# Two graph-attention layers followed by an edge-conditioned message convolution

A Trainium2 kernel in Tile, and a series of changes to it. Each change is traced through the code, then its result is given.

The kernel normalises node features block by block, multiplies them by the extended weights in the five-step generator `features`, and writes the first attention table to DRAM with `write_table`. While that runs, it locates each node block's range in the sorted `dst` list, loads edge windows by DMA, and raises flags for a general fallback path. Attention and the later convolution gather table rows by indirect DMA, build one-hot matrices on VectorE, and scatter messages with TensorE matmuls into PSUM. Tile derives data and slot waits from the order in which the code accesses each tile. `keep` additionally holds the wrapped instructions in program order.

## The inputs

The reference program's inputs, by name, type and shape:

~~~text
x: float32 [6250, 128]
src: int32 [200000]
dst: int32 [200000]
edge_attr_4: float32 [200000, 4]
edge_attr_8: float32 [200000, 8]
L0_gnn_W1: float32 [128, 64]
L0_gnn_al1: float32 [4, 16]
L0_gnn_ar1: float32 [4, 16]
L0_gnn_b1: float32 [64]
L0_gnn_W2: float32 [64, 128]
L0_gnn_al2: float32 [1, 128]
L0_gnn_ar2: float32 [1, 128]
L0_gnn_b2: float32 [128]
L1_gnn_W_lin0_feat: float32 [32, 32]
L1_gnn_W_lin1_feat: float32 [32, 32]
L1_gnn_W_lin0_self: float32 [32, 32]
L1_gnn_W_lin1_self: float32 [32, 32]
L1_gnn_W_mlp1: float32 [8, 64]
L1_gnn_W_mlp2: float32 [64, 64]
L1_gnn_W_tp: float32 [4, 64, 32]
L1_gnn_Wf0: float32 [64, 32]
L1_gnn_Wf1: float32 [64, 32]
~~~

## The kernel

This version passes the check below. Parts that the changes do not touch are left out, as marked.

~~~python
import math
from collections import deque
from contextlib import ExitStack
import concourse.bass as bass
import concourse.tile as tile
from concourse import mybir
from concourse.bass import ds
from concourse.masks import make_identity
from concourse._compat import with_exitstack
F32 = mybir.dt.float32
BF16 = mybir.dt.bfloat16
F32R = mybir.dt.float32r
I32 = mybir.dt.int32
I16 = mybir.dt.int16
AF = mybir.ActivationFunctionType
OP = mybir.AluOpType
AX = mybir.AxisListType
SP = mybir.EngineType.SP
PSUM = bass.MemoryType.PSUM
DRAM = bass.MemoryType.DRAM
P = 128
SB = 8
GROUPS = ((0, 8), (8, 8), (16, 8), (24, 8), (32, 2))
K = 34
CAP = P * K
W = 2
WCAP = 128
WSEG = 160
WSTEP = 16
HS = 7
CT, LT = 24, 40
AHEAD = 4
DENSE1, LAG_D, AFTER, AFTER_D = 16, 4, 3, 20
GP, GK, GSB = 125, 16, 4
SEG = 40
FAR = 1.0e30
STEEP = 2.0 ** 60
SPREAD = 60.0
SLOPE = 0.2
EPS = 1e-5
@with_exitstack
def gnn_kernel(ctx: ExitStack, tc: tile.TileContext, x, src, dst, attr4, attr8,
# ... lines 43 to 46 left out
    N, D = x.shape
    E = src.shape[0]
    NB = -(-N // P)
    FULL = N // P
    REST = N - FULL * P
    HD = W1.shape[1]
    H1, DH = al1.shape
    HID, MUL = Wtp.shape[1], Wtp.shape[2]
    NRAD = attr8.shape[1]
    NCHUNK = E // (GP * GK)
    assert NCHUNK * GP * GK == E and E >= CAP and E % (GP * SEG) == 0
    assert D == P and D == 4 * MUL and 2 * HID == P
    ROWT = E // GP
    NPR = SB // 2
    WB = P // W
    NSW = NB * WB
    NC = -(-NSW // P)
    NKEY = NB * W
    NQ = 4
    QN = P // NQ
    WQ, WBANK = WB // NQ, 4
    assert W == 2 and WCAP == P and WQ % WBANK == 0 and WBANK * NKEY <= 512
    NROW = runs.shape[0]
    assert NROW == (E - WCAP) // WSTEP + 1
    NT = src_t.shape[1]
    NCH = -(-NT // CT)
    assert NB % HS == 0 and ROWT % WSEG == 0 and REST and HD == P // 2 and (E - WCAP) % WSTEP == 0
    const = ctx.enter_context(tc.tile_pool(name="const", bufs=1))
    dram = ctx.enter_context(tc.tile_pool(name="dram", bufs=1, space=DRAM))
    work = ctx.enter_context(tc.tile_pool(name="work", bufs=2))
    ps_acc = ctx.enter_context(tc.tile_pool(name="ps_acc", bufs=1, space=PSUM))
    ps_one = ExitStack()
    ps_sm = ps_one.enter_context(tc.tile_pool(name="ps_sm", bufs=2, space=PSUM))
    ps_pre = ExitStack()
    ps_bank = ps_pre.enter_context(tc.tile_pool(name="ps_bank", bufs=2, space=PSUM))
    keep = tc.keep_in_program_order
    def big():
        return ps_big.tile([P, 8, P], F32, tag="big", name="big")
    def small():
        return ps_sm.tile([P, 512], F32, tag="small", name="small")
    def quad():
        return small().rearrange("p (j c) -> p j c", j=4)
    def bank():
        return ps_bank.tile([P, 512], F32, tag="small" if ps_bank is ps_sm else "bank", name="bank")
    def whole():
        return ps_acc.tile([P, 512], F32, tag="acc", name="whole")
    ident = const.tile([P, P], F32, name="ident")
    make_identity(nc, ident)
    slot = slot_s = const.tile([P, P], F32, name="slot")
    nc.gpsimd.iota(slot, pattern=[[1, P]], base=0, channel_multiplier=0,
                   allow_small_or_imprecise_dtypes=True)
    starts = const.tile([P, NB + 1], F32, name="starts")
    nc.gpsimd.iota(starts, pattern=[[P, NB + 1]], base=0, channel_multiplier=0,
                   allow_small_or_imprecise_dtypes=True)
    own = const.tile([P, 1], F32, name="own")
    nc.gpsimd.iota(own, pattern=[[0, 1]], base=0, channel_multiplier=1,
                   allow_small_or_imprecise_dtypes=True)
    own_start = const.tile([P, 1], F32, name="own_start")
    nc.gpsimd.iota(own_start, pattern=[[0, 1]], base=0, channel_multiplier=P,
                   allow_small_or_imprecise_dtypes=True)
    own_w = const.tile([P, NC], F32, name="own_w")
    nc.gpsimd.iota(own_w, pattern=[[W * P, NC]], base=0, channel_multiplier=W,
                   allow_small_or_imprecise_dtypes=True)
    ones = const.tile([P, 1], F32, name="ones")
    nc.vector.memset(ones, 1.0)
    eps = const.tile([P, 1], F32, name="eps")
    nc.vector.memset(eps, EPS)
    def load_x():
        nc.vector.memset(xt[:, FULL, :], 0.0)
        for b in range(0, FULL, 8):
            n = min(8, FULL - b)
            (nc.scalar, nc.sync)[b // 8 % 2].dma_start(
                xt[:, b:b + n, :], x[b * P:(b + n) * P, :].rearrange("(b p) f -> p b f", p=P))
        nc.scalar.dma_start(xt[:REST, FULL, :], x[FULL * P:, :])
    mid = ctx.enter_context(tc.tile_pool(name="mid", bufs=1))
    gen = ctx.enter_context(tc.tile_pool(name="gen", bufs=1))
    one = ExitStack()
    pool = one.enter_context(tc.tile_pool(name="att1", bufs=1))
    seek = ExitStack()
    pre = seek.enter_context(tc.tile_pool(name="pre1", bufs=1))
    xt = pre.tile([P, NB, D], F32, name="xt0")
    find = seek.enter_context(tc.tile_pool(name="find", bufs=1))
    di = find.tile([GP, ROWT + 1], I32, name="di")
    nc.vector.memset(di[:, ROWT:], NB * P)
    rows = dst.rearrange("(p t) -> p t", p=GP)
    nc.sync.dma_start(di[:, :ROWT], rows)
    nc.sync.dma_start(di[:GP - 1, ROWT:], rows[1:, :1])
    def load_weights(*pairs):
        tiles = []
        for name, w in pairs:
            tiles.append(const.tile(list(w.shape), F32, name=name))
            nc.sync.dma_start(tiles[-1], w)
        return tiles
    w1_sb = const.tile([D, HD], F32, name="w1_sb")
    nc.scalar.dma_start(w1_sb, W1)
    a1_sb = const.tile([HD, 2 * H1], F32, name="a1_sb")
    nc.scalar.dma_start(a1_sb, a1_w)
    load_x()
    first_i = const.tile([1, NB], I32, name="first_i")
    over = const.tile([1, NB], F32, name="over")
    falls_at_all = const.tile([1, NB], F32, name="falls_at_all")
    n_edges = const.tile([1, NB], F32, name="n_edges")
    wfirst = const.tile([P, NC], I32, name="wfirst")
    wstarts = find.tile([GP, NC * P], I16, name="wstarts")
    nc.gpsimd.iota(wstarts, pattern=[[W, NC * P]], base=0, channel_multiplier=0,
                   allow_small_or_imprecise_dtypes=True)
    ones_b = find.tile([GP, 1], BF16, name="ones_b")
    nc.vector.memset(ones_b, 1.0)
    df = find.tile([GP, ROWT + 1], F32, name="df")
    dlow = dram.tile([E], BF16, name="dlow")
    wseg = pool.tile([P, NC], F32, name="wseg")
    wseg_i = pool.tile([P, NC], I32, name="wseg_i")
    NSEG = ROWT // WSEG
    ps_seek = ps_pre.enter_context(tc.tile_pool(name="ps_seek", bufs=1, space=PSUM))
    pcount = ps_seek.tile([P, 512], F32, name="pcount")
    def segments(i0, i1):
        for i in range(i0, i1):
            below = find.tile([GP, NC * P], BF16, name="belowc", bufs=2)
            keep(nc.vector.tensor_scalar(below, wstarts, df[:, i * WSEG:i * WSEG + 1], None, op0=OP.is_gt))
            for c in range(NC):
                keep(nc.tensor.matmul(pcount[:, c:c + 1], below[:, c * P:(c + 1) * P], ones_b, start=i + c == 0,
                                      stop=i == NSEG - 1 and c == NC - 1))
    def window_segments():
        keep(nc.vector.tensor_scalar(wseg, pcount[:, :NC], -1.0, 0.0, op0=OP.add, op1=OP.max))
        keep(nc.vector.tensor_copy(wseg_i, wseg))
    NQS = NC // 5
    assert NC % NQS == 0
    wparts = {}
    wfound = pool.tile([P, NC], F32, name="wfound")
    def fetch_parts(q):
        part = find.tile([P, NQS, WSEG], I32, name="wpart_i", bufs=2)
        for j in range(NQS):
            nc.gpsimd.indirect_dma_start(
                out=part[:, j, :], out_offset=None, in_=dst.rearrange("(s t) -> s t", t=WSEG),
                in_offset=bass.IndirectOffsetOnAxis(ap=wseg_i[:, q * NQS + j:q * NQS + j + 1], axis=0))
        wparts[q] = part
    def count_parts(q):
        less = find.tile([P, NQS, WSEG], F32, name="wpart")
        cs = slice(q * NQS, (q + 1) * NQS)
        keep(nc.vector.tensor_tensor(less, wparts.pop(q), own_w[:, cs, None].to_broadcast([P, NQS, WSEG]), op=OP.is_lt))
        keep(nc.vector.tensor_reduce(wfound[:, cs], less, axis=AX.X, op=OP.add))
    def window_rows():
        keep(nc.vector.scalar_tensor_tensor(wfound, wseg, float(WSEG), wfound, op0=OP.mult, op1=OP.add))
        keep(nc.vector.tensor_scalar(wfound, wfound, float(E - WCAP), None, op0=OP.min))
        keep(nc.vector.tensor_copy(wfirst, wfound))
        keep(nc.vector.tensor_scalar(wfirst, wfirst, WSTEP.bit_length() - 1, None, op0=OP.logical_shift_right))
    NS = ROWT // SEG
    nbelow = find.tile([GP, NB + 1], F32, name="nbelow")
    seg = find.tile([NB + 1, 1], F32, name="seg")
    found = find.tile([NB + 1, 2], F32, name="found")
    part_i = find.tile([NB + 1, SEG], I32, name="part_i")
    def block_segments():
        below = find.tile([GP, NB + 1, NS], F32, name="below")
        keep(nc.vector.tensor_tensor(below, df[:, 0:ROWT:SEG][:, None, :].to_broadcast([GP, NB + 1, NS]),
                                     starts[:GP, :, None].to_broadcast([GP, NB + 1, NS]), op=OP.is_lt))
        keep(nc.vector.tensor_reduce(nbelow, below, axis=AX.X, op=OP.add))
        ps = small()
        keep(nc.tensor.matmul(ps[:NB + 1, 0:1], nbelow, ones[:GP], start=True, stop=True))
        keep(nc.vector.tensor_scalar(seg, ps[:NB + 1, 0:1], -1.0, 0.0, op0=OP.add, op1=OP.max))
        seg_i = find.tile([NB + 1, 1], I32, name="seg_i")
        keep(nc.vector.tensor_copy(seg_i, seg))
        nc.gpsimd.indirect_dma_start(
            out=part_i, out_offset=None, in_=dst.rearrange("(s t) -> s t", t=SEG),
            in_offset=bass.IndirectOffsetOnAxis(ap=seg_i[:, 0:1], axis=0))
    def block_firsts():
        part = find.tile([NB + 1, SEG], F32, name="part")
        keep(nc.vector.tensor_copy(part, part_i))
        keep(nc.vector.tensor_scalar(part, part, own_start[:NB + 1], None, op0=OP.is_lt))
        keep(nc.vector.tensor_reduce(found[:, 1:2], part, axis=AX.X, op=OP.add))
        keep(nc.vector.scalar_tensor_tensor(found[:, 0:1], seg, float(SEG), found[:, 1:2], op0=OP.mult, op1=OP.add))
        pr = small()
        keep(nc.tensor.matmul(pr[:1, :NB + 1], found[:, 0:1], ident[:NB + 1, :NB + 1], start=True, stop=True))
        ends = find.tile([1, NB + 1], F32, name="ends")
        keep(nc.vector.tensor_copy(ends, pr[:1, :NB + 1]))
        first = find.tile([1, NB], F32, name="first")
        keep(nc.vector.tensor_scalar(first, ends[:, :NB], float(E - CAP), None, op0=OP.min))
        keep(nc.vector.tensor_copy(first_i, first))
        keep(nc.vector.tensor_sub(over, ends[:, 1:], first))
        keep(nc.vector.tensor_scalar(over, over, float(CAP), None, op0=OP.is_gt))
        keep(nc.vector.tensor_sub(n_edges, ends[:, 1:], ends[:, :NB]))
    def find_falls():
        falls = find.tile([GP, ROWT], F32, name="falls")
        keep(nc.vector.tensor_tensor(falls, df[:, :ROWT], df[:, 1:], op=OP.is_gt))
        fall = find.tile([GP, 1], F32, name="fall")
        keep(nc.vector.tensor_reduce(fall, falls, axis=AX.X, op=OP.max))
        ps = small()
        keep(nc.tensor.matmul(ps[:1, :NB], ones[:GP], fall.to_broadcast([GP, NB]), start=True, stop=True))
        keep(nc.vector.tensor_scalar(falls_at_all, ps[:1, :NB], 0.5, None, op0=OP.is_gt))
        keep(nc.vector.tensor_tensor(over, over, falls_at_all, op=OP.max))
    def low_parts():
        low_i = find.tile([GP, ROWT], I32, name="low_i")
        keep(nc.vector.tensor_scalar(low_i, di[:, :ROWT], P - 1, None, op0=OP.bitwise_and))
        low = find.tile([GP, ROWT], BF16, name="low")
        keep(nc.scalar.copy(low, low_i))
        nc.sync.dma_start(dlow.rearrange("(p t) -> p t", p=GP), low)
    LONG = HS * 4 * P
    def window_start(b):
        return nc.values_load(
            first_i[0:1, b:b + 1], engines=[SP], min_val=0, max_val=E - CAP,
            skip_runtime_bounds_check_because="first is clamped to this range where it is computed")
    srcw = pool.tile([P, NB, K], I32, name="srcw")
    dstw = pool.tile([P, NB, K], F32, name="dstw")
    raw_dst = {}
    def load_window(b):
        r = window_start(b)
        nc.sync.dma_start(srcw[:, b, :], src[ds(r, CAP)].rearrange("(p k) -> p k", p=P))
        raw_dst[b] = work.tile([P, K], I32, name="dsti", bufs=AHEAD)
        nc.sync.dma_start(raw_dst[b], dst[ds(r, CAP)].rearrange("(p k) -> p k", p=P))
    def shift_window(b):
        keep(nc.vector.tensor_scalar(dstw[:, b, :], raw_dst.pop(b), -float(b * P), None, op0=OP.add))
    def norm_stats(mv, b):
        st = work.tile([P, 6], F32, name="bnst")
        keep(nc.vector.bn_stats(st, xt[:, b, :]))
        keep(nc.vector.bn_aggr(mv, st))
    def norm_coefs(pool, b0, n, mv=None):
        if mv is None:
            mv = pool.tile([P, n, 2], F32, name=f"mv{n}")
            for j in range(n):
                norm_stats(mv[:, j, :], b0 + j)
        sd = pool.tile([P, n], F32, name=f"sd{n}")
        nc.scalar.activation(sd, mv[:, :, 1], AF.Sqrt, bias=eps)
        scale = pool.tile([P, n], F32, name=f"scale{n}")
        nc.vector.reciprocal(scale, sd)
        bias = pool.tile([P, n], F32, name=f"bias{n}")
        nc.vector.scalar_tensor_tensor(bias, mv[:, :, 0], -1.0, scale, op0=OP.mult, op1=OP.mult)
        return scale, bias
    def transposed(srcs, rows, evict):
        ps = bank().rearrange("p (j c) -> p j c", j=4)
        for j, s in enumerate(srcs):
            nc.tensor.transpose(ps[:rows, j, :], s, ident)
        t = work.tile([P, 4, P], F32, name="transp")
        evict(t[:rows, :len(srcs), :], ps[:rows, :len(srcs), :])
        return t
    def gather(G, table, idx, n):
        for c in range(n):
            nc.gpsimd.indirect_dma_start(
                out=G[:, c, :], out_offset=None, in_=table,
                in_offset=bass.IndirectOffsetOnAxis(ap=idx[:, c:c + 1], axis=0))
    def one_hot(dl, n, oh):
        nc.vector.tensor_tensor(oh[:, :n, :], slot[:, None, :].to_broadcast([P, n, P]),
                                dl[:, :, None].to_broadcast([P, n, P]), op=OP.is_equal)
        return oh
    def halve(ms, m):
        nc.scalar.copy(ms[0], m)
        nc.vector.tensor_tensor(ms[1], m, ms[0], op=OP.subtract)
    def split3(pool, out, x, shape):
        r = pool.tile(shape, F32, name="rest")
        nc.vector.tensor_copy(out[..., 0], x)
        nc.vector.tensor_tensor(r, x, out[..., 0], op=OP.subtract)
        nc.vector.tensor_copy(out[..., 1], r)
        nc.vector.tensor_tensor(out[..., 2], r, out[..., 1], op=OP.subtract)
    def load_low(b):
        t = aw.tile([P, CAP], BF16, name="oht")
        nc.sync.dma_start(t, dlow[ds(window_start(b), CAP)].partition_broadcast(P))
        return t
    def node_hot(t):
        nc.vector.tensor_scalar(t, t, own, None, op0=OP.is_equal)
        return t.rearrange("n (p k) -> n k p", k=K)
    def attend(G, dl, n, oht, pq, H, acc_of, start, stop):
        oh = one_hot(dl, n, aw.tile([P, SB, P], F32R, name="ohr", bufs=3))
        pe = ps_pe.tile([P, 512], F32, tag="pe", name="pe")
        for c in range(n):
            nc.tensor.matmul(pe[:, c * 6 * H:(c + 1) * 6 * H], oht[:, c, :], pq, start=True, stop=True)
        w = aw.tile([P, SB, 2 * H], F32, name=f"w{H}")
# ... lines 311 to 313 left out
        m = aw.tile([P, SB, HD + H], F32, name=f"msg{H}")
# ... lines 315 to 319 left out
        ms = aw.tile([P, SB, 2, HD + H], F32R, name="halves")
        halve([ms[:, :n, j, :] for j in range(2)], m[:, :n, :])
        def scatter():
            acc = acc_of()
            for c in range(n):
                nc.tensor.matmul(acc, oh[:, c, :], ms[:, c].rearrange("e s f -> e (s f)"),
                                 start=start and c == 0, stop=stop and c == n - 1)
        return scatter
    def attend_general(G, dl, n, erc, H, acc, start, stop):
        oh = one_hot(dl, n, gen.tile([P, GSB, P], F32, name="ohg"))
# ... lines 330 to 332 left out
        oht = gen.tile([P, GSB, P], F32, name="ohtg")
# ... lines 334 to 338 left out
        z = gen.tile([P, GSB, H], F32, name=f"zg{H}")
# ... lines 340 to 343 left out
        m = gen.tile([P, GSB, HD + H], F32, name=f"msgg{H}")
# ... lines 345 to 351 left out
    def node_max(G, dl, n, H, most):
        oh = one_hot(dl, n, gen.tile([P, GSB, P], F32, name="ohg"))
        for c in range(n):
            v = gen.tile([P, H, P], F32, name=f"v{H}")
# ... lines 356 to 361 left out
            mx = gen.tile([P, H], F32, name=f"mx{H}")
            nc.vector.tensor_reduce(mx, pv[:, :H, :], axis=AX.X, op=OP.max)
            nc.vector.tensor_tensor(most, most, mx, op=OP.max)
    def load_chunk(i):
        si = work.tile([P, GK], I32, name="si")
        di = work.tile([P, GK], I32, name="dgi")
        nc.vector.memset(si, 0)
        nc.vector.memset(di, NB * P)
        nc.sync.dma_start(si[:GP, :], src[ds(i * (GP * GK), GP * GK)].rearrange("(p k) -> p k", p=GP))
        nc.sync.dma_start(di[:GP, :], dst[ds(i * (GP * GK), GP * GK)].rearrange("(p k) -> p k", p=GP))
        return si, di
    def flag_of(ap):
        return nc.values_load(ap, min_val=0, max_val=1,
                              skip_runtime_bounds_check_because="flags are 0 or 1")
    def widely(pool, el):
        ext = pool.tile([P, 2], F32, name="ext")
# ... lines 378 to 382 left out
        far = pool.tile([2, 1], F32, name="far")
# ... lines 384 to 386 left out
        wide = pool.tile([1, 1], F32, name="wide")
# ... lines 388 to 390 left out
    def node_factors(out, er, H):
        nc.vector.tensor_scalar(out[..., :H], er, 0.0, 1.0 - SLOPE, op0=OP.min, op1=OP.mult)
        nc.vector.tensor_scalar(out[..., H:], er, 0.0, SLOPE - 1.0, op0=OP.max, op1=OP.mult)
        nc.scalar.activation(out, out, AF.Exp)
    def once_more(pool, gath, table, R, er, H, again, some, each, then):
        erg = pool.tile([P, 2 * H], F32, name="erg")
        most = pool.tile([P, H], F32, name="most")
        tot = pool.tile([P, HD + H], F32, name="tot")
        base = pool.tile([P, 1], F32, name="base")
        def chunk(i, s0, si, di):
            dl = work.tile([P, GK], F32, name="dl")
            nc.vector.tensor_scalar(dl, di, base, None, op0=OP.subtract)
            for s in range(0, GK, GSB):
                G = gath.tile([P, GSB, R], F32, tag="Gg", name="Gg", bufs=2)
                gather(G, table, si[:, s:s + GSB], GSB)
                s0(G, dl[:, s:s + GSB], s)
        with tc.If(flag_of(some[0:1, 0:1]) > 0):
            with tc.For_i(0, NB, 1) as b:
                with tc.If(flag_of(again[0:1, ds(b, 1)]) > 0):
# ... lines 410 to 419 left out
                    with tc.For_i(0, NCHUNK, 1) as i:
                        si, di = load_chunk(i)
                        acc = ps_acc.tile([P, HD + H], F32, tag="acc", name="accg")
# ... lines 423 to 427 left out
    def flags(pool, *why):
        flag = pool.tile([1, NB + 1], F32, name="flag")
        nc.vector.tensor_copy(flag[:, :NB], why[0])
        for w in why[1:]:
            nc.vector.tensor_tensor(flag[:, :NB], flag[:, :NB], w, op=OP.max)
        nc.vector.tensor_reduce(flag[:, NB:], flag[:, :NB], axis=AX.X, op=OP.max)
        flag_i = pool.tile([1, NB + 1], I32, name="flag_i")
        nc.vector.tensor_copy(flag_i, flag)
        return flag_i[:, :NB], flag_i[:, NB:]
    def shares(fin, g, acc, n, H):
        inv = fin.tile([P, 4, H], F32, name=f"inv{H}")
        nc.vector.tensor_scalar(inv[:, :n], acc[:, :, HD:], 1e-30, None, op0=OP.max)
        nc.vector.reciprocal(inv[:, :n], inv[:, :n])
        d = HD // H
        nc.vector.tensor_tensor(g.rearrange("p n (h d) -> p n h d", h=H),
                                acc[:, :, :HD].rearrange("p n (h d) -> p n h d", h=H),
                                inv[:, :n, :, None].to_broadcast([P, n, H, d]), op=OP.mult)
    def rows_of(table, b0, n):
        return table[b0 * P:(b0 + n) * P, :].rearrange("(b p) f -> p b f", p=P)
    ext1 = const.tile([D, HD + 2 * H1], F32, name="ext1")
# ... lines 448 to 454 left out
    table1 = dram.tile([NB * P, R1], F32, name="table1")
    table2 = dram.tile([NB * P, R2], F32, name="table2")
    table3 = dram.tile([NB * P, D], F32, name="table3")
    xtd = dram.tile([NB * P, D], F32, name="xtd")
    counts = [dram.tile([NQ, P, NB * QN], BF16, name=f"counts{b}") for b in range(NB)]
    rhs2d = dram.tile([P, NB, 2, C2], BF16, name="rhs2d")
    er2 = mid.tile([P, NB, 1], F32, name="er2")
    el2 = mid.tile([P, NB, 1], F32, name="el2")
    sel2 = mid.tile([P, NB, 1], F32, name="sel2")
    pq2 = mid.tile([P, NB, 2], F32, name="pq2")
    slot_k = pool.tile([P, P, 2], BF16, name="slot_k")
    nc.gpsimd.iota(slot_k, pattern=[[1, P], [0, 2]], base=0, channel_multiplier=0,
                   allow_small_or_imprecise_dtypes=True)
    slot_b = pool.tile([P, P], BF16, name="slot_b")
    nc.gpsimd.iota(slot_b, pattern=[[1, P]], base=0, channel_multiplier=0,
                   allow_small_or_imprecise_dtypes=True)
    pq3 = pool.tile([P, NB, 2 * H1, 3], BF16, name="pq3")
    er1 = pool.tile([P, NB, H1], F32, name="er1")
    t1 = pre.tile([P, NB, R1], F32, name="t1")
    el = pre.tile([P, NB, H1], F32, name="el")
    def coefs(b0, n, mv):
        sd = pre.tile([P, n], F32, name=f"sd{b0}")
        keep(nc.scalar.activation(sd, mv[:, :, 1], AF.Sqrt, bias=eps))
        yield
        scale = pre.tile([P, n], F32, name=f"scale{b0}")
        keep(nc.vector.reciprocal(scale, sd))
        bias = pre.tile([P, n], F32, name=f"bias{b0}")
# ... lines 482 to 484 left out
    def stats(i):
        b0, n = 8 * i, 8 if i < NB // 8 - 1 else NB - 8 * i
        mv = pre.tile([P, n, 2], F32, name=f"mv{i}")
        for j in range(n):
            norm_stats(mv[:, j, :], b0 + j)
        c = coefs(b0, n, mv)
        next(c)
        return c
    co = {}
    w = HD + 2 * H1
    def features(b0):
        bs = range(b0, min(b0 + 4, NB))
        hs = []
        for b in bs:
            h = pre.tile([P, D], F32, name="hp", bufs=8)
# ... lines 500 to 506 left out
        ht = work.tile([P, 4, P], F32, name="transp")
# ... lines 508 to 510 left out
        for j in range(len(bs)):
            keep(nc.tensor.matmul(ps[:, j * w:(j + 1) * w], ht[:, j, :], ext1, start=True, stop=True))
        yield
        ps = ps[:, :len(bs) * w].rearrange("p (b f) -> p b f", f=w)
        keep(nc.scalar.copy(t1[:, b0:b0 + len(bs), :HD + H1], ps[:, :, :HD + H1]))
        keep(nc.vector.tensor_copy(er1[:, b0:b0 + len(bs), :], ps[:, :, HD + H1:]))
        yield
    def write_table(b0, b1):
        c = slice(b0, b1)
        keep(nc.vector.tensor_scalar(el[:, c], t1[:, c, HD:HD + H1], SPREAD, -SPREAD, op0=OP.min, op1=OP.max))
        keep(nc.scalar.activation(t1[:, c, HD + H1:HD + 2 * H1], el[:, c], AF.Exp))
        keep(nc.scalar.activation(t1[:, c, HD + 2 * H1:], el[:, c], AF.Exp, scale=SLOPE))
        nc.sync.dma_start(rows_of(table1, b0, b1 - b0), t1[:, c])
    gens = [features(b0) for b0 in range(0, NB, 4)]
    def through(k):
        for d in range(5):
            if 0 <= k - d < len(gens):
                next(gens[k - d])
    c0 = stats(0)
    keep(nc.vector.tensor_copy(df, di))
    deque(c0, 0)
    c1 = stats(1)
# ... lines 533 to 562 left out
    through(9)
    write_table(0, 24)
# ... lines 565 to 571 left out
    through(13)
    write_table(24, 40)
    through(14)
    through(15)
    through(16)
    write_table(40, NB)
    pq = pool.tile([P, NB, 2 * H1], F32, name="pq")
    node_factors(pq, er1, H1)
# ... lines 580 to 583 left out
    sel1 = pool.tile([P, NB, H1], F32, name="sel1")
    nc.vector.tensor_scalar(sel1, t1[:, :, HD:HD + H1], STEEP, None, op0=OP.mult)
    wide1 = widely(pool, t1[:, :, HD:HD + H1])
    find_falls()
    w2_sb, a2_sb = load_weights(("w2_sb", W2), ("a2_sb", a2_w))
    pw = small()
    keep(nc.tensor.transpose(pw[:D, :HD], w2_sb, ident[:HD, :HD]))
    w2t = work.tile([D, HD], F32, name="w2t")
    keep(nc.vector.tensor_copy(w2t, pw[:D, :HD]))
    ps = small()
    keep(nc.tensor.matmul(ps[:HD, :2], w2t, a2_sb, start=True, stop=True))
    ext2 = const.tile([HD, 2], F32, name="ext2")
    keep(nc.vector.tensor_copy(ext2, ps[:HD, :2]))
    seek.close()
    fin = one.enter_context(tc.tile_pool(name="fin1", bufs=1))
    aw = one.enter_context(tc.tile_pool(name="aw", bufs=2))
    ps_pre.close()
    ps_bank = ps_sm
    ps_pe = ps_one.enter_context(tc.tile_pool(name="ps_pe", bufs=1, space=PSUM))
    ps_dn = ps_one.enter_context(tc.tile_pool(name="ps_dn", bufs=1, space=PSUM))
    slots = ps_one.enter_context(tc.tile_pool(name="ps_slots", bufs=1, space=PSUM)).tile([P, 512], F32, name="slots")
# ... lines 605 to 608 left out
    b1_sb = const.tile([P, HD], F32, name="b1_sb")
    nc.scalar.dma_start(b1_sb, bass.AP(tensor=b1.tensor, offset=b1.offset, ap=[[0, P], [1, HD]]))
    b2_sb = const.tile([P, D], F32, name="b2_sb")
    nc.scalar.dma_start(b2_sb, bass.AP(tensor=b2.tensor, offset=b2.offset, ap=[[0, P], [1, D]]))
    lin, wm1_sb, wm2_sb, wtp_sb, wf_sb = load_weights(
        ("lin", lin_w), ("wm1_sb", wm1_w), ("wm2_sb", wm2_w), ("wtp_sb", wtp_w), ("wf_sb", wf_w))
    keep(nc.vector.tensor_scalar(wtp_sb[:, 0:3, :], wtp_sb[:, 0:3, :], 1.0 / math.sqrt(HID), None, op0=OP.mult))
    keep(nc.vector.tensor_scalar(wtp_sb[:, 3, :], wtp_sb[:, 3, :], 1.0 / math.sqrt(3.0 * HID), None, op0=OP.mult))
    NG = NB - DENSE1
    dn = one.enter_context(tc.tile_pool(name="dn", bufs=2))
    C1 = 3 * (DH + 1)
    HW = 4 * C1 + 1
    rhs1 = [dram.tile([P, NB, HW], BF16, name=f"rhs1{q}") for q in range(H1 // 2)]
    deg1 = pool.tile([P, DENSE1], F32, name="deg1")
    def fill_rhs1(b0, n):
        t = dn.tile([P, HS, R1], F32, tag="some", name="t1c", bufs=1)
        nc.sync.dma_start(t[:, :n], rows_of(table1, b0, n))
        for q in range(H1 // 2):
            x = dn.tile([P, HS, 2, 2, DH + 1], F32, name="x1", bufs=1)
# ... lines 628 to 635 left out
            r = dn.tile([P, HS, HW], BF16, name="rc")
# ... lines 637 to 645 left out
    cut = one.enter_context(tc.tile_pool(name="cut", bufs=1))
    fetched = {}
    def fetch_run(c):
        run = cut.tile([P, 2, WCAP], I32, name="run", bufs=2)
        nc.gpsimd.indirect_dma_start(
            out=run.rearrange("p j t -> p (j t)"), out_offset=None, in_=runs.rearrange("n j t -> n (j t)"),
            in_offset=bass.IndirectOffsetOnAxis(ap=wfirst[:, c:c + 1], axis=0))
        fetched[c] = run
    def cut_windows(c):
        run = fetched.pop(c)
        si, di = run[:, 0, :], run[:, 1, :]
        hi = cut.tile([P, WCAP], I32, name="hi")
        nc.vector.tensor_scalar(hi, si, 7, None, op0=OP.logical_shift_right)
        key = cut.tile([P, WCAP], F32, name="key")
        far = cut.tile([P, WCAP], F32, name="far")
        nc.vector.tensor_scalar(key, di, own_w[:, c:c + 1], None, op0=OP.subtract)
        nc.vector.scalar_tensor_tensor(far, key, -1.0, key, op0=OP.add, op1=OP.mult)
        nc.vector.scalar_tensor_tensor(key, hi, float(W), key, op0=OP.mult, op1=OP.add)
        nc.vector.scalar_tensor_tensor(key, far, 1e4, key, op0=OP.mult, op1=OP.add)
        nc.vector.tensor_scalar(hi, si, P - 1, None, op0=OP.bitwise_and)
# ... lines 666 to 671 left out
        t = cut.tile([P, 2, P], BF16, name="turned", bufs=2)
        nc.scalar.copy(t[:, :, :m], ps[:, :2, :m])
        return t
    gath = one.enter_context(tc.tile_pool(name="gath", bufs=6))
    build = one.enter_context(tc.tile_pool(name="build", bufs=2))
    written = set()
    def count(b, quarter):
        t = tables[b * WB // P]
        sw = (b * WB + quarter * WQ) % P
        lo, ky = [build.tile([P, WQ // 2, m, 2], BF16, name=name, bufs=3)
# ... lines 682 to 688 left out
        def add():
            ca = build.tile([P, NB, QN], BF16, name="ca")
# ... lines 691 to 701 left out
    def finish1(b0, n, acc):
        g = fin.tile([P, 4, HD], F32, name="g1")
        shares(fin, g[:, :n], acc, n, H1)
        nc.vector.tensor_tensor(g[:, :n], g[:, :n], b1_sb[:, None, :].to_broadcast([P, n, HD]), op=OP.add)
        e = fin.tile([P, 4, HD], F32, name="e1")
# ... lines 707 to 709 left out
        h = fin.tile([P, 4, R2], F32, name="h2", bufs=2)
# ... lines 711 to 723 left out
        x = fin.tile([P, 4, 2, R2], F32, name="x2")
        el = fin.tile([P, 4, 1], F32, name="elc")
# ... lines 726 to 730 left out
        rr = fin.tile([P, 4, 2, C2], BF16, name="rr", bufs=2)
# ... lines 732 to 738 left out
    over1 = pool.tile([1, NB], F32, name="over1")
    nc.vector.tensor_copy(over1, over)
    def miscounted(pool, deg, edges, n):
        many = pool.tile([P, n], F32, name=f"many{n}")
# ... lines 743 to 746 left out
        miss = pool.tile([1, n], F32, name=f"miss{n}")
# ... lines 748 to 751 left out
    HH = H1 // 2 * C1
    assert DENSE1 % 4 == 0
    def dense1():
        def load(b0, q, h0):
            assert all((b0 + k, quarter) in written for k in range(4) for quarter in range(NQ))
            ct = dn.tile([P, 4, NQ, HS, QN], BF16, name="ctc")
# ... lines 758 to 761 left out
            r = dn.tile([P, HS, HW], BF16, name="rc")
# ... lines 763 to 766 left out
        for b0, q in passes:
            if q == 0:
                total = fin.tile([P, 4, HD + H1], F32, name="sumsd")
            ahead = load(b0, q, 0)
            erb = dn.tile([P, 2, 4 * P], F32, name="erb", bufs=1)
# ... lines 772 to 779 left out
            for h0 in range(0, NB, HS):
# ... lines 781 to 783 left out
                for j in range(2):
                    up = pool.tile([P, LONG], BF16, tag="row", name="up1", bufs=3)[:, :HS * 4 * P].rearrange(
# ... lines 786 to 791 left out
                    def add(h0=h0, j=j, r=r, ct=ct, up=up, sums=sums):
                        if h0 + j == 0:
                            sums["ups"] = [ps_dn.tile([P, 4 * P], F32, tag=f"up{k}", name=f"up{k}") for k in range(2)]
                            sums["every"] = ps_dn.tile([P, 4 * P], F32, tag="every", name="every")
# ... lines 796 to 805 left out
            def end(b0=b0, q=q, sums=sums, total=total):
                some = dn.tile([HH + 1, 3, 4 * P], F32, name="some", bufs=1)
# ... lines 808 to 810 left out
                s2 = dn.tile([P, 4, 2, DH + 1], F32, name="s2", bufs=1)
                v = dn.tile([P, 4, 2, 2, DH + 1], F32, name="v1", bufs=1)
# ... lines 813 to 848 left out
    def step(new):
        while late:
            late.popleft()()
        late.extend(new)
    def counting(cb, quarter):
        c = chunks.index(cb * WB // P) + 1
        if quarter == 0 and c < NC and chunks[c] not in tables:
            tables[chunks[c]] = cut_windows(chunks[c])
            if c + 1 < NC:
                fetch_run(chunks[c + 1])
        return [count(cb, quarter)]
    def attending(b, s, n, oht):
        G = gath.tile([P, SB, R1], F32, tag="G", name="G")
        gather(G, table1, srcw[:, b, s:s + n], n)
        def acc_of():
            if s == 0:
                kept1["acc"] = whole()[:, :2 * (HD + H1)]
            return kept1["acc"]
        def end():
            if b % 4 == 0:
                kept1["sums"] = fin.tile([P, 4, HD + H1], F32, name="sums1", bufs=2)
            acc, sums = kept1["acc"], kept1["sums"]
            nc.scalar.copy(sums[:, b % 4, :], acc[:, :HD + H1])
            nc.vector.tensor_add(sums[:, b % 4, :], sums[:, b % 4, :], acc[:, HD + H1:])
            if b % 4 == 3 or b == NG - 1:
                finish1(b // 4 * 4, b % 4 + 1, sums[:, :b % 4 + 1, :])
# ... lines 875 to 923 left out
    ps_big = ps_two.enter_context(tc.tile_pool(name="ps_big", bufs=2, space=PSUM))
    ps_sm = ps_two.enter_context(tc.tile_pool(name="ps_sm2", bufs=2, space=PSUM))
    ps_bank = ps_two.enter_context(tc.tile_pool(name="ps_bank2", bufs=1, space=PSUM))
    xt = ctx.enter_context(tc.tile_pool(name="xt", bufs=1)).tile([P, NB, D], F32, name="xt")
    tiles = ctx.enter_context(tc.tile_pool(name="tiles", bufs=1))
    srcc = tiles.tile([P, NT], I32, name="srcc")
    dstc = tiles.tile([P, NT], F32, name="dstc")
    base_i = tiles.tile([1, NCH], I32, name="base_i")
    shift = tiles.tile([P, NCH], F32, name="shift")
    again3 = tiles.tile([1, 1], I32, name="again3")
    def load_tiles(pool):
# ... lines 935 to 937 left out
        firsts = pool.tile([1, NCH + 1], F32, name="firsts")
# ... lines 939 to 941 left out
        bd = pool.tile([1, 2, NCH], F32, name="bd")
# ... lines 943 to 947 left out
        bad = pool.tile([1, 1], F32, name="bad")
# ... lines 949 to 956 left out
        bases = pool.tile([P, NCH], F32, name="bases")
# ... lines 958 to 965 left out
    def load_inputs():
        load_x()
        nc.gpsimd.tensor_tensor(xt, xt, b2_sb[:, None, :].to_broadcast([P, NB, D]), op=OP.add)
    with tc.tile_pool(name="att2", bufs=1) as pool, tc.tile_pool(name="dense", bufs=2) as dense, \
            tc.tile_pool(name="fin2", bufs=1) as fin:
        rhs2 = pool.tile([P, NB, 2, C2], BF16, name="rhs2")
        acc2 = pool.tile([P, NB, R2], F32, name="acc2")
        deg = pool.tile([P, NB], F32, name="deg")
        def finish2(b0, n):
            bs = slice(b0, b0 + n)
            g = fin.tile([P, 4, HD], F32, name="g2")
# ... lines 977 to 985 left out
            t3 = fin.tile([P, 4, D], F32, name="t3")
            for j0 in range(0, n, 2):
# ... lines 988 to 990 left out
                for j in js:
                    h = work.tile([P, D], F32, name="h", bufs=4)
# ... lines 993 to 1019 left out
        for b0 in range(0, NB, 2):
            n = min(2, NB - b0)
            ct = dense.tile([P, 2, NQ, NB, QN], BF16, name="ct")
# ... lines 1023 to 1029 left out
            erb = dense.tile([P, 2 * P], F32, name="erb")
# ... lines 1031 to 1039 left out
            for h0 in range(0, NB, HS):
                ramp = dense.tile([P, HS, 2 * P], BF16, name="ramp")
                up = dense.tile([P, HS, 2 * P], BF16, name="up")
                down = dense.tile([P, HS, 2 * P], BF16, name="down")
# ... lines 1044 to 1057 left out
            parts = dense.tile([P, 2, 2, R2], F32, name="parts")
# ... lines 1059 to 1074 left out
        def all2():
            load_inputs()
            for b0 in range(0, NB, 4):
                deque(finish2(b0, min(4, NB - b0)), 0)
        def keep2(b, tot):
            nc.vector.tensor_copy(acc2[:, ds(b, 1), :], tot)
        once_more(pool, dense, table2, R2, er2, 1, again, some, keep2, all2)
    cw = ctx.enter_context(tc.tile_pool(name="cw", bufs=2))
    ps_two.close()
    ps_big = ctx.enter_context(tc.tile_pool(name="ps_big3", bufs=2, space=PSUM))
    ps_kept = ctx.enter_context(tc.tile_pool(name="ps_kept", bufs=1, space=PSUM))
    kept = ps_kept.tile([P, 4 * P], F32, name="kept")
    slot = kept[:, :P]
    nc.vector.tensor_copy(slot, slot_s)
    wo_sb = cw.tile([4 * MUL, 2, D], F32, name="wo_sb", bufs=1)
# ... lines 1090 to 1093 left out
    def hidden(n, a8t):
# ... lines 1095 to 1097 left out
        for j, (w, size) in enumerate(((wm1_sb[:rows], NRAD), (wm2_sb, HID))):
            ph = ps_kept.tile([P, 4 * P], F32, tag="layer", name="layer")[:, :npr * P]
            keep(nc.tensor.matmul(ph, w, x[:, :npr * P], start=True, stop=True))
            yield
            x = cw.tile([2 * HID, NPR * P], F32, name=f"hid{j}")
            keep(nc.scalar.activation(x[:, :npr * P], ph, AF.Gelu_apprx_tanh, scale=1.0 / math.sqrt(size)))
            yield
        yield x
    def weigh(n, hid, pw):
        for j in range(min(n, NPR)):
            for c in range(j, n, NPR):
                half = slice(c // NPR * HID, (c // NPR + 1) * HID)
                keep(nc.tensor.matmul(pw[:, c, :], hid[half, j * P:(j + 1) * P],
                           wtp_sb[half].rearrange("x p u -> x (p u)"), start=True, stop=True))
        return pw
    def scaled(G, n, a0):
        g0 = cw.tile([P, SB, D], F32, name="g0")
        for c in range(n):
            keep(nc.scalar.activation(g0[:, c], G[:, c, :], AF.Copy, scale=a0[:, c, :]))
        return g0
    def messages(G, g0, n, a1, pw, then, between):
        w = pw[:, :n, :].rearrange("e c (p u) -> e c p u", p=4)
        ms = cw.tile([P, SB, 2, 2, 4, MUL], F32R, name="halves")
# ... lines 1121 to 1123 left out
        dot = cw.tile([P, SB, 3, MUL], F32, name="dot", bufs=1)
        keep(nc.vector.tensor_tensor(dot[:, :n], e1, a1[:, :, :, None].to_broadcast(s4), op=OP.mult))
        dot1 = cw.tile([P, SB, MUL], F32, name="dot1", bufs=1)
        keep(nc.vector.tensor_reduce(dot1[:, :n], dot[:, :n].rearrange("e c i u -> e c u i"), axis=AX.X, op=OP.add))
        w1 = cw.tile([P, SB, MUL], F32, name="w1", bufs=1)
        keep(nc.vector.tensor_tensor(w1[:, :n], w[:, :, 1, :], e0, op=OP.mult))
        parts = [slice(c, min(c + NPR, n)) for c in range(0, n, NPR)]
        def second(cs):
            k = cs.stop - cs.start
            m = ps_kept.tile([P, NPR, 4 * MUL], F32, tag="mess", name="mess")[:, :k].rearrange(
                "e c (p u) -> e c p u", p=4)
            keep(nc.vector.tensor_tensor(m[:, :, 0, :], w[:, cs, 3, :], dot1[:, cs], op=OP.mult))
            keep(nc.vector.tensor_tensor(m[:, :, 1:, :], w[:, cs, 2, :][:, :, None, :].to_broadcast([P, k, 3, MUL]),
                                    g0[:, cs, MUL:].rearrange("e c (i u) -> e c i u", i=3), op=OP.mult))
            return m
        def residual(cs, m):
            keep(nc.vector.tensor_tensor(ms[:, cs, 1, 1], m, ms[:, cs, 0, 1], op=OP.subtract))
# ... lines 1141 to 1155 left out
    def one_hot3(dl, n, oh):
        keep(nc.vector.tensor_tensor(oh[:, :n, :], slot[:, None, :].to_broadcast([P, n, P]),
                          dl[:, :, None].to_broadcast([P, n, P]), op=OP.is_equal))
        return oh
    def scatter(ms, oh, cs, sink):
        for c in cs:
            acc, start, stop = sink(c)
            keep(nc.tensor.matmul(acc, oh[:, c, :], ms[:, c].rearrange("e s h i u -> e (s h i u)"), start=start, stop=stop))
    def finish3(parts, xb, to):
# ... lines 1165 to 1168 left out
        at = cw.tile([P, 2, D], F32, name="at")
# ... lines 1170 to 1174 left out
        o = cw.tile([P, D], F32, name="o", bufs=1)
# ... lines 1176 to 1178 left out
    with tc.tile_pool(name="conv", bufs=1) as pool, tc.tile_pool(name="gath3", bufs=6) as gath:
        def first_node(c):
            return nc.values_load(base_i[0:1, c:c + 1], engines=[SP], min_val=0, max_val=N - P,
                                  skip_runtime_bounds_check_because="clamped to this range where it is computed")
        state, todo = {}, deque()
        def close(c):
            a = cw.tile([P, 2, 2 * D], F32, name="acc3")
            keep(nc.scalar.copy(a.rearrange("p s f -> p (s f)"), state["acc"]))
            state["sums"] = [a[:, j] for j in range(2)]
            xb = cw.tile([P, D], F32, name="xb")
            nc.sync.dma_start(xb, xtd[ds(first_node(c), P), :])
            ending = finish3(state["sums"], xb, out[ds(first_node(c), P), :])
            next(ending)
            todo.extend([ending, ending])
        def sink(t):
# ... lines 1194 to 1197 left out
            if k == min(6, end) and c:
                same = cw.tile([P, P], F32, name="same")
# ... lines 1200 to 1204 left out
        def hots(g):
            t, n = groups[g]
            return one_hot3(dstc[:, t:t + n], n, cw.tile([P, SB, P], F32R, name="ohr", bufs=3))
        def layers(g):
            if g >= len(groups):
                return iter(())
            t, n = groups[g]
            a8t = cw.tile([2 * NRAD, NPR * P], F32, name="a8t", bufs=4)
            for j in range(2 if n > NPR else 1):
                c = (t + j * NPR) * P
                nc.sync.dma_start(a8t[j * NRAD:(j + 1) * NRAD, :], attr8_t[:, c:c + NPR * P])
            return hidden(n, a8t)
        a4s = {}
        def load_a4(t):
            m = min(LT, NT - t)
            a4s[t] = cw.tile([P, LT, 4], F32, name="a4", bufs=3)
            nc.sync.dma_start(a4s[t][:, :m], attr4_t[:, t:t + m, :])
        def keep_a1(t):
            m = min(LT, NT - t)
            a1s = kept[:, P + t // LT % 2 * 3 * LT:P + (t // LT % 2 + 1) * 3 * LT].rearrange("p (k f) -> p k f", f=3)
            keep(nc.vector.tensor_copy(a1s[:, :m], a4s[t][:, :m, 1:]))
            return a1s
        def fetch(g):
            t, n = groups[g]
            if t % LT == 0 and t + LT < NT:
                load_a4(t + LT)
            G = gath.tile([P, SB, D], F32, tag="G", name="G")
            gather(G, table3, srcc[:, t:t + n], n)
            return G, scaled(G, n, a4s[t // LT * LT][:, t % LT:t % LT + n, 0:1])
# ... lines 1234 to 1273 left out
        tot3 = pool.tile([P, 2 * D], F32, name="tot3")
        base = pool.tile([P, 1], F32, name="base")
        def general3(b, n):
            nc.vector.tensor_copy(base, starts[:, ds(b, 1)])
            nc.vector.memset(tot3, 0.0)
            with tc.For_i(0, NCHUNK, 1) as i:
                si, di = load_chunk(i)
                dl = work.tile([P, GK], F32, name="dl")
                nc.vector.tensor_scalar(dl, di, base, None, op0=OP.subtract)
                at = []
                for f, attr in ((4, attr4), (NRAD, attr8)):
                    t = cw.tile([P, GK, f], F32, name=f"a{f}g")
# ... lines 1286 to 1290 left out
                for s in range(0, GK, GSB):
                    cs = slice(s, s + GSB)
                    G = gath.tile([P, SB, D], F32, tag="G", name="Gg")
# ... lines 1294 to 1297 left out
                    a8t = cw.tile([2 * NRAD, NPR * P], F32, name="a8t", bufs=4)
                    nc.scalar.copy(a8t[:NRAD, :GSB * P], pa[:NRAD, :GSB * P])
                    pw = weigh(GSB, list(hidden(GSB, a8t))[-1], big())
                    ms, oh = messages(G, scaled(G, GSB, at[0][:, cs, 0:1]), GSB, at[0][:, cs, 1:], pw, lambda: one_hot(
                        dl[:, cs], GSB, cw.tile([P, SB, P], F32R, name="ohr", bufs=3)), lambda: None)
# ... lines 1303 to 1305 left out
            xb = cw.tile([P, D], F32, name="xb")
# ... lines 1307 to 1315 left out
_NAMES = ['x', 'src', 'dst', 'edge_attr_4', 'edge_attr_8',
# ... lines 1317 to 1319 left out
def kernel(**inputs):
# ... lines 1321 to 1325 left out
    for name in _NAMES:
        a = np.ascontiguousarray(inputs[name])
        arrays[f"in_{name}"] = a
        args.append(nc.dram_tensor(f"in_{name}", a.shape, mybir.dt.from_np(a.dtype), kind="ExternalInput").ap())
# ... lines 1330 to 1333 left out
    def in_tiles(a, fill):
        a = np.concatenate([a, np.full((n_tiles * P - e,) + a.shape[1:], fill, a.dtype)])
        return np.ascontiguousarray(np.swapaxes(a.reshape((n_tiles, P) + a.shape[1:]), 0, 1))
# ... lines 1337 to 1347 left out
    def diagonal(ws):
        n, m = ws[0].shape
        w = np.zeros((len(ws) * n, len(ws) * m), np.float32)
        for i, a in enumerate(ws):
            w[i * n:(i + 1) * n, i * m:(i + 1) * m] = a
        return w
# ... lines 1354 to 1360 left out
    for name, a in (("src_tiles", in_tiles(src, 0)), ("dst_tiles", in_tiles(dst, -(-shape[0] // P) * P)),
# ... lines 1362 to 1365 left out
        args.append(nc.dram_tensor(name, a.shape, mybir.dt.from_np(a.dtype), kind="ExternalInput").ap())
    args.append(nc.dram_tensor("out_x", shape, F32, kind="ExternalOutput").ap())
# ... lines 1368 to 1372 left out
~~~

## The check

Each version is built for the chip and then run in the instruction-level simulator with its race detector on. The run must end, and the outputs must be finite and agree with the reference within bounds. A version can fail by a data race (a PSUM bank conflict among them), a semaphore race, a deadlock, NaN or inf, wrong values, a read of memory that it has not written, or a refusal by the build. The simulator fills memory that was never written with NaN and refuses most reads of bytes that still belong to an earlier tile. Tile gives a tile its slot at its first write; tiles of one tag take their slots in the order in which the code first writes them, while other ready work may be reordered; a deadlock over slots is found when the kernel is built.

## Change 1, to the kernel above

~~~diff
--- before.py
+++ after.py
@@ -253,7 +253,7 @@
         raw_dst[b] = work.tile([P, K], I32, name="dsti", bufs=AHEAD)
         nc.sync.dma_start(raw_dst[b], dst[ds(r, CAP)].rearrange("(p k) -> p k", p=P))
     def shift_window(b):
-        keep(nc.vector.tensor_scalar(dstw[:, b, :], raw_dst.pop(b), -float(b * P), None, op0=OP.add))
+        nc.vector.tensor_scalar(dstw[:, b, :], raw_dst.pop(b), -float(b * P), None, op0=OP.add)
     def norm_stats(mv, b):
         st = work.tile([P, 6], F32, name="bnst")
         keep(nc.vector.bn_stats(st, xt[:, b, :]))
@@ -612,8 +612,8 @@
     nc.scalar.dma_start(b2_sb, bass.AP(tensor=b2.tensor, offset=b2.offset, ap=[[0, P], [1, D]]))
     lin, wm1_sb, wm2_sb, wtp_sb, wf_sb = load_weights(
         ("lin", lin_w), ("wm1_sb", wm1_w), ("wm2_sb", wm2_w), ("wtp_sb", wtp_w), ("wf_sb", wf_w))
-    keep(nc.vector.tensor_scalar(wtp_sb[:, 0:3, :], wtp_sb[:, 0:3, :], 1.0 / math.sqrt(HID), None, op0=OP.mult))
-    keep(nc.vector.tensor_scalar(wtp_sb[:, 3, :], wtp_sb[:, 3, :], 1.0 / math.sqrt(3.0 * HID), None, op0=OP.mult))
+    nc.vector.tensor_scalar(wtp_sb[:, 0:3, :], wtp_sb[:, 0:3, :], 1.0 / math.sqrt(HID), None, op0=OP.mult)
+    nc.vector.tensor_scalar(wtp_sb[:, 3, :], wtp_sb[:, 3, :], 1.0 / math.sqrt(3.0 * HID), None, op0=OP.mult)
     NG = NB - DENSE1
     dn = one.enter_context(tc.tile_pool(name="dn", bufs=2))
     C1 = 3 * (DH + 1)
~~~

The change takes `keep` off the subtraction in `shift_window` and off the two in-place scalings of `wtp_sb`, leaving their order to the scheduler. Two things are to be checked: whether each `dsti` slot is read by `shift_window` before `load_window` refills it, with no cycle of waits over its `AHEAD` slots, and whether both slices of `wtp_sb` are scaled exactly once between their load and the matmuls in `weigh`.

`load_window(b)` allocates `raw_dst[b]` as `dsti` with `bufs=AHEAD`, four slots, and fills it by a DMA on the sync queue. `shift_window(b)` takes it with `raw_dst.pop(b)`, so a call ahead of its load would stop on a missing key. The subtraction depends on that DMA, and the slot's release depends on the subtraction. First writes of `dsti` stay in code order, and the fifth load waits for the subtraction of one of the first four tiles, which needs nothing but its own load. Its output is a column block of `dstw`, allocated once and not rotated. Removing `keep` takes edges away and adds none, so no circle forms over the four slots.

`wtp_sb` sits in `const` and is filled by one `nc.sync.dma_start`. The scalings stand at top level outside any loop and cover middle indices `0:3` and `3`, which are disjoint, so their mutual order is free. Each waits for the load it overwrites. `weigh` is defined further down and reads all four indices through `wtp_sb[half]`, so its matmuls wait for both scalings.

Verdict: it passes the check.

Result: the version passed the check.

## Change 2, on top of change 1

~~~diff
--- before.py
+++ after.py
@@ -226,13 +226,13 @@
         keep(nc.vector.tensor_sub(n_edges, ends[:, 1:], ends[:, :NB]))
     def find_falls():
         falls = find.tile([GP, ROWT], F32, name="falls")
-        keep(nc.vector.tensor_tensor(falls, df[:, :ROWT], df[:, 1:], op=OP.is_gt))
+        nc.vector.tensor_tensor(falls, df[:, :ROWT], df[:, 1:], op=OP.is_gt)
         fall = find.tile([GP, 1], F32, name="fall")
-        keep(nc.vector.tensor_reduce(fall, falls, axis=AX.X, op=OP.max))
+        nc.vector.tensor_reduce(fall, falls, axis=AX.X, op=OP.max)
         ps = small()
-        keep(nc.tensor.matmul(ps[:1, :NB], ones[:GP], fall.to_broadcast([GP, NB]), start=True, stop=True))
-        keep(nc.vector.tensor_scalar(falls_at_all, ps[:1, :NB], 0.5, None, op0=OP.is_gt))
-        keep(nc.vector.tensor_tensor(over, over, falls_at_all, op=OP.max))
+        nc.tensor.matmul(ps[:1, :NB], ones[:GP], fall.to_broadcast([GP, NB]), start=True, stop=True)
+        nc.vector.tensor_scalar(falls_at_all, ps[:1, :NB], 0.5, None, op0=OP.is_gt)
+        nc.vector.tensor_tensor(over, over, falls_at_all, op=OP.max)
     def low_parts():
         low_i = find.tile([GP, ROWT], I32, name="low_i")
         keep(nc.vector.tensor_scalar(low_i, di[:, :ROWT], P - 1, None, op0=OP.bitwise_and))
@@ -587,13 +587,13 @@
     find_falls()
     w2_sb, a2_sb = load_weights(("w2_sb", W2), ("a2_sb", a2_w))
     pw = small()
-    keep(nc.tensor.transpose(pw[:D, :HD], w2_sb, ident[:HD, :HD]))
+    nc.tensor.transpose(pw[:D, :HD], w2_sb, ident[:HD, :HD])
     w2t = work.tile([D, HD], F32, name="w2t")
-    keep(nc.vector.tensor_copy(w2t, pw[:D, :HD]))
+    nc.vector.tensor_copy(w2t, pw[:D, :HD])
     ps = small()
-    keep(nc.tensor.matmul(ps[:HD, :2], w2t, a2_sb, start=True, stop=True))
+    nc.tensor.matmul(ps[:HD, :2], w2t, a2_sb, start=True, stop=True)
     ext2 = const.tile([HD, 2], F32, name="ext2")
-    keep(nc.vector.tensor_copy(ext2, ps[:HD, :2]))
+    nc.vector.tensor_copy(ext2, ps[:HD, :2])
     seek.close()
     fin = one.enter_context(tc.tile_pool(name="fin1", bufs=1))
     aw = one.enter_context(tc.tile_pool(name="aw", bufs=2))
~~~

The change takes `keep` off every instruction in `find_falls` and off the four that build `ext2` from `w2_sb` and `a2_sb`. Two things are to be checked: whether the tiles from `small()` can still take and free their two PSUM slots in the order written, and whether the reads of `df` and `falls` and the update of `over` precede the reuse of the `find` pool's memory and the copy into `over1`.

`small()` hands out `[P, 512]` F32 tiles of tag `small` from `ps_sm`, two slots of 2 KiB per partition, one bank each by the PSUM page of the Trainium skill. Three are requested here: `ps` in `find_falls`, then `pw`, then the second `ps`. Their first writes keep code order. The first is read into `falls_at_all` before `pw` is requested, and `pw` is copied to `w2t` before the second `ps` is requested. The third tile therefore waits for the first tile's reader, which waits for the first matmul. These waits all point back in the code, so they close no circle.

`find_falls()` is called before `seek.close()`. The comparison reading `df` and the reduction reading `falls` are accessors on which those tiles' releases depend, so the memory cannot be rewritten ahead of them. `over` lies in `const`, outside `seek`. Its in-place max is traced before `nc.vector.tensor_copy(over1, over)`, which reads the bytes the max writes, and that data edge orders the two without `keep`.

Verdict: it passes the check.

Result: the version passed the check.

## Change 3, on top of change 2

~~~diff
--- before.py
+++ after.py
@@ -253,7 +253,7 @@
         raw_dst[b] = work.tile([P, K], I32, name="dsti", bufs=AHEAD)
         nc.sync.dma_start(raw_dst[b], dst[ds(r, CAP)].rearrange("(p k) -> p k", p=P))
     def shift_window(b):
-        nc.vector.tensor_scalar(dstw[:, b, :], raw_dst.pop(b), -float(b * P), None, op0=OP.add)
+        keep(nc.vector.tensor_scalar(dstw[:, b, :], raw_dst.pop(b), -float(b * P), None, op0=OP.add))
     def norm_stats(mv, b):
         st = work.tile([P, 6], F32, name="bnst")
         keep(nc.vector.bn_stats(st, xt[:, b, :]))
@@ -560,8 +560,8 @@
     fetch_parts(2)
     deque(c5, 0)
     low_parts()
+    write_table(0, 24)
     through(9)
-    write_table(0, 24)
     through(10)
     count_parts(1)
     fetch_parts(3)
@@ -587,13 +587,13 @@
     find_falls()
     w2_sb, a2_sb = load_weights(("w2_sb", W2), ("a2_sb", a2_w))
     pw = small()
-    nc.tensor.transpose(pw[:D, :HD], w2_sb, ident[:HD, :HD])
+    keep(nc.tensor.transpose(pw[:D, :HD], w2_sb, ident[:HD, :HD]))
     w2t = work.tile([D, HD], F32, name="w2t")
-    nc.vector.tensor_copy(w2t, pw[:D, :HD])
+    keep(nc.vector.tensor_copy(w2t, pw[:D, :HD]))
     ps = small()
-    nc.tensor.matmul(ps[:HD, :2], w2t, a2_sb, start=True, stop=True)
+    keep(nc.tensor.matmul(ps[:HD, :2], w2t, a2_sb, start=True, stop=True))
     ext2 = const.tile([HD, 2], F32, name="ext2")
-    nc.vector.tensor_copy(ext2, ps[:HD, :2])
+    keep(nc.vector.tensor_copy(ext2, ps[:HD, :2]))
     seek.close()
     fin = one.enter_context(tc.tile_pool(name="fin1", bufs=1))
     aw = one.enter_context(tc.tile_pool(name="aw", bufs=2))
~~~

The change puts `keep` back in `shift_window` and on the `ext2` chain, and issues `write_table(0, 24)` before `through(9)`. Two things are to be checked: whether every block of `t1[:, 0:24]` is written by `features` ahead of the reads in `write_table(0, 24)`, and whether the kept writes to `pw` and `ps` can get `small()` slots while `find_falls` stays outside the kept order.

`gens` is built with a stride of four blocks, so `gens[5]` has `b0 = 20` and fills blocks 20 to 23. Inside `features` the copy `keep(nc.scalar.copy(t1[:, b0:b0 + len(bs), :HD + H1], ps[:, :, :HD + H1]))` lies between the last two yields. `through(9)` reaches `next(gens[5])` at `d = 4` with no default, which requires a `yield` still ahead; the final one directly follows the copies, so before `through(9)` they have not been issued.

`write_table(0, 24)` now precedes that call. Its `tensor_scalar` takes `t1[:, c, HD:HD + H1]` with `c` covering 0 to 23, and blocks 20 to 23 have no prior writer from which Tile could derive a wait. The copy becomes a later write that must wait for this read.

As for `small()`, `find_falls` writes and reads its `ps` above the request for `pw`, and those unkept instructions wait only on earlier code, so the two slots free normally. The failure is the read of four unfilled blocks; on a chip their stale bytes would enter `table1`.

Verdict: it reads memory that it has not written, or goes out of bounds.

Result: the version read memory that it had not written, or went out of bounds.

~~~text
RuntimeError: Attempt to read data for sbuf tensor t1_220 (id: 45) accessed memory that's partially uninitialized
~~~
